# A change to a kernel

A Trainium2 kernel in raw Bass. Each change is traced through the code before it is run; then its result is given, and at the end why.

## The inputs

From the reference program:

~~~python
kernel_name = 'mk_seq_preln_d1_jaxref_r2_18dd4c'
_drawn_inputs = setup_inputs
def setup_inputs(seed: int=0):
    np.random.seed(seed)
    _w = jnp.asarray
    def _L0_attn_setup():
        import jax, jax.numpy as jnp
        import numpy as np
        N_HEADS = 16
        WINDOW = 128
        def _sliding_window_bias(seq_len: int) -> jnp.ndarray:
            i = jnp.arange(seq_len)[:, None]
            j = jnp.arange(seq_len)[None, :]
            allowed = jnp.abs(i - j) <= WINDOW
            return jnp.where(allowed, 0.0, -jnp.inf).astype(jnp.float32)
        key = jax.random.key(seed)
        ks = jax.random.split(key, 6)
        B, S, D = (2, 1024, 512)
        std = 0.02
        x = jax.random.normal(ks[0], (B, S, D), dtype=jnp.float32)
        wq = jax.random.normal(ks[1], (D, D), dtype=jnp.float32) * std
        wk = jax.random.normal(ks[2], (D, D), dtype=jnp.float32) * std
        wv = jax.random.normal(ks[3], (D, D), dtype=jnp.float32) * std
        wo = jax.random.normal(ks[4], (D, D), dtype=jnp.float32) * std
        bq = jnp.zeros((D,), jnp.float32)
        bk = jnp.zeros((D,), jnp.float32)
        bv = jnp.zeros((D,), jnp.float32)
        bo = jnp.zeros((D,), jnp.float32)
        return {'x': x, 'wq': wq, 'bq': bq, 'wk': wk, 'bk': bk, 'wv': wv, 'bv': bv, 'wo': wo, 'bo': bo}
    _L0_attn_in = _L0_attn_setup()
    def _L0_ffn_setup():
        import jax, jax.numpy as jnp
        import numpy as np
        IN_FEATURES = 512
        OUT_FEATURES = 512
        B, S = (8, 2048)
        key = jax.random.key(seed)
        kx, kw = jax.random.split(key)
        x = jax.random.normal(kx, (B, S, IN_FEATURES), dtype=jnp.float32)
        weight = jax.random.normal(kw, (OUT_FEATURES, IN_FEATURES), dtype=jnp.float32) * 0.1
        bias = jnp.zeros((OUT_FEATURES,), dtype=jnp.float32)
        return {'x': x, 'weight': weight, 'bias': bias}
    _L0_ffn_in = _L0_ffn_setup()
    _d = {'L0_attn_x': _L0_attn_in['x'], 'L0_attn_wq': _L0_attn_in['wq'], 'L0_attn_bq': _L0_attn_in['bq'], 'L0_attn_wk': _L0_attn_in['wk'], 'L0_attn_bk': _L0_attn_in['bk'], 'L0_attn_wv': _L0_attn_in['wv'], 'L0_attn_bv': _L0_attn_in['bv'], 'L0_attn_wo': _L0_attn_in['wo'], 'L0_attn_bo': _L0_attn_in['bo'], 'L0_ffn_weight': _L0_ffn_in['weight'], 'L0_ffn_bias': _L0_ffn_in['bias']}
    _x0 = _d['L0_attn_x']
    _d['L0_attn_x'] = jax.random.normal(jax.random.fold_in(jax.random.key(seed), 1), (4, 2048, 512), dtype=_x0.dtype)
    del _x0
    return _d
def setup_inputs(seed=0):
    import zlib
    import numpy as np
    out = dict(_drawn_inputs(seed))
    spreads = {'L0_attn_bq': (0.0, 0.8),
     'L0_attn_bk': (0.0, 0.8),
     'L0_attn_bv': (0.0, 0.1),
     'L0_attn_bo': (0.0, 0.1),
     'L0_ffn_bias': (0.0, 0.1)}
    factors = {'L0_attn_wq': 7.621, 'L0_attn_wk': 7.45, 'L0_attn_wv': 3.438}
    for name, (base, spread) in spreads.items():
        noise = np.random.default_rng([zlib.crc32(name.encode()), seed]).standard_normal(out[name].shape)
        drawn = base * np.exp(spread * noise) if base else spread * noise
        out[name] = jnp.asarray(drawn.astype(out[name].dtype))
    for name, factor in factors.items():
        out[name] = (out[name] * factor).astype(out[name].dtype)
    return out
~~~

## The kernel

This version passes the check below. Parts that the changes do not touch are left out, as marked.

~~~python
from contextlib import ExitStack
import concourse.bass as bass
from concourse import mybir
F32 = mybir.dt.float32
F32R = mybir.dt.float32r
BF16 = mybir.dt.bfloat16
ALU = mybir.AluOpType
ACT = mybir.ActivationFunctionType
AX_X = mybir.AxisListType.X
P = 128
BATCH, SEQ, D = 4, 2048, 512
HEADS = 16
DH = D // HEADS
SCALE = DH ** -0.5
EPS = 1e-5
KT = D // P
GROUPS = D // P
HG = P // DH
ROWS = BATCH * SEQ
BLOCKS = ROWS // P
CB = 4
CHUNKS = BLOCKS // CB
CHUNK = CB * P
SLOTS = CB * GROUPS
RING = 2 * CB
WIN = 3 * P
SEQ_CHUNKS = SEQ // CHUNK
PAIRS = 4
YR = 2 * PAIRS
AHEAD = 4
MASKED = -1e30
FAR = 3e38
ROUND = 1.5 * 2.0 ** 23
QMAX, QMIN = 127.0, -128.0
PLAN = {0: ["Q2"], 1: ["Q3"], 2: ["X0", "O"], 3: ["X1", "V0"], 4: ["X2", "V1"], 5: ["X3", "K0"], 6: ["O"],
        7: ["K1"], 8: ["K2"], 9: ["K3"], 10: ["O"], 11: ["V2"], 12: ["V3"], 13: ["Q0"], 14: ["O"], 15: ["Q1"]}
HEAD = ["wk", "wv", "X0", "X1", "X2", "X3", "wq", "K0", "K1", "K2", "K3", "Q0", "Q1", "wo", "V0", "V1", "V2", "V3"]
HEAD_START = [name for name in HEAD if name[0] != "w"]
WEIGHTS = [name[1] for name in HEAD if name[0] == "w"]
LAST_PLAN = {9: "W0", 11: "W1", 12: "W2", 13: "W3"}
def step_units(first, last):
    out = []
    for s in range(SLOTS):
        for u in PLAN[s]:
            kind, i = u[0], int(u[1:] or 0)
            if kind == "O" and first and s < GROUPS:
                continue
            if last and not (kind == "O" or (kind == "Q" and i >= 2)):
                continue
            out.append((s, kind, i))
        if last and s in LAST_PLAN:
            out.append((s, "W", int(LAST_PLAN[s][1:])))
    return out
FULL = step_units(False, False)
WITH_HI = "X"
HI_FULL = sum(k in WITH_HI for _, k, _ in FULL)
def preln_block_kernel(nc, x, wq, bq, wk, bk, wv, bv, wo, bo, wf, bf, out):
# ... lines 58 to 61 left out
    with ctx:
        def sb(name, shape, dt):
            return ctx.enter_context(nc.sbuf_tensor(name, shape, dt))
        def sem(name):
            return ctx.enter_context(nc.semaphore(name))
# ... lines 67 to 73 left out
        v = sb("v", [P, RING, D], F32)
        probs = sb("probs", [P, 2 * HG, WIN], F32)
        PT_W = HG * WIN + P
        probs_t = sb("probs_t", [P, 2, PT_W], F32)
        att = sb("att", [P, 2, GROUPS, P], F32)
        att_hi = sb("att_hi", [P, GROUPS, P], F32R)
        att_lo = sb("att_lo", [P, GROUPS, P], F32R)
# ... lines 81 to 88 left out
        ident_b = sb("ident_b", [P, P], BF16)
        mask = sb("mask", [P, WIN], BF16)
        neg_max = sb("neg_max", [P, 2 * HG], F32)
        row_sum = sb("row_sum", [P, 2 * HG], F32)
        inv_sum = sb("inv_sum", [P, 2, HG], F32)
        spread = sb("spread", [P, 2, HG, DH], F32)
        bn = sb("bn", [P, 2, 6], F32)
        bn_x1 = sb("bn_x1", [P, 2, 6], F32)
# ... lines 97 to 108 left out
        banks = [ctx.enter_context(nc.psum_tensor(f"bank{i}", [P, 512], F32)) for i in range(8)]
        scores = banks[0:4]
        t_bank = banks[4:6]
        o_bank = banks[6]
        pj = banks[7]
        head_bank = [banks[7], banks[6], banks[5], banks[4]]
# ... lines 115 to 137 left out
        out_even = sem("out_even")
        out_odd = sem("out_odd")
        pv_done = sem("pv_done")
        att_done = sem("att_done")
        att_high = sem("att_high")
        att_low = sem("att_low")
# ... lines 144 to 166 left out
        def count(value):
            return max(value, 0) if isinstance(value, int) else value
        def hold(eng):
            eng.sem_inc(held)
        UNIT0 = len(HEAD_START) - 1
        HI0 = sum(u[0] in WITH_HI for u in HEAD_START)
        def units(c, first, last):
            lst, hi = [], 0
            base = UNIT0 + c * len(FULL) + (1 if first else 0)
            for j, (s, kind, i) in enumerate(step_units(first, last)):
                lst.append((s, kind, i, base + j, HI0 + c * HI_FULL + hi))
                hi += kind in WITH_HI
            return lst
        def out_unit(c, first, last, s):
            return next(u for t, kind, _, u, _ in units(c, first, last) if t == s and kind == "O")
        def steps(eng, step):
            step(0, 0, True, False, 0)
            step(1, 1, False, False, 1)
            with eng.Fori(0, (CHUNKS - 4) // SEQ_CHUNKS) as t:
                for i in range(2, 2 + SEQ_CHUNKS):
                    step(t * SEQ_CHUNKS + i, i % 2, False, False, i % SEQ_CHUNKS)
            step(CHUNKS - 2, 0, False, False, SEQ_CHUNKS - 2)
            step(CHUNKS - 1, 1, False, True, SEQ_CHUNKS - 1)
        def seen(phase, s):
            q = s // GROUPS
            if s < 0:
                phase, q = (phase - 1) % SEQ_CHUNKS, CB - 1
            return (1 if phase == 0 and q == 0 else 0), (2 if phase == SEQ_CHUNKS - 1 and q == CB - 1 else 3)
        END = (0, 2)
        stage = [probs[:, :, :].rearrange("p a b -> p (a b)")[:, 0:KT * D].rearrange("p (t n) -> p t n", t=KT),
                 probs_t[:, :, :].rearrange("p a b -> p (a b)")[:, 0:KT * D].rearrange("p (t n) -> p t n", t=KT)]
        weights = {"q": wq, "k": wk, "v": wv, "o": wo}
        NW = len(weights)
# ... lines 200 to 202 left out
        y_in = [y_in_pair[i // 2][:, i % 2, :] for i in range(YR)]
        y_t = [probs_t[:, :, :].rearrange("p a b -> p (a b)")[:, i * D:(i + 1) * D] for i in range(4)]
        y_base_pair = [v[:, 2 * i:2 * i + 2, :] for i in range(PAIRS)]
        y_base = [v[:, i, :] for i in range(YR)]
        int_rows, int_cols = (att[:, i, :, :].rearrange("p g r -> p (g r)").bitcast(BF16).rearrange("p (i n) -> p i n", i=2)
                              for i in range(2))
        y_bank_t = [scores[i][:, 0:D // 2].bitcast(BF16) for i in range(2)]
        y_bank_m = [scores[2 + i] for i in range(2)]
        def previous_out(c, first, last, q):
            if q > 0:
                if first and q == 1:
                    return 0
                return out_unit(c, first, last, (q - 1) * GROUPS + 2) + 1
            if isinstance(c, int) and c == 0:
                return 0
            if isinstance(c, int) and c == CHUNKS:
                return out_unit(CHUNKS - 1, False, True, SLOTS - 2) + 1
            place = [j for j, (s, kind, _) in enumerate(FULL) if kind == "O"][-1]
            return UNIT0 + (c - 1) * len(FULL) + place + 1
        block = ctx.enter_context(nc.Block())
        @block.sync
        def _(sp):
            def load_x(c):
                sp.dma_start(x_in[:, :, :], x_blocks[:, bass.ds(c * CB, CB), :]).then_inc(x_loaded, 16)
            def load_res(b, parity):
                sp.dma_start(x_res[:, parity, :], x_blocks[:, bass.ds(b, 1), :]).then_inc(res_loaded[parity], 16)
# ... lines 229 to 242 left out
            def load_y(p, i):
                sp.dma_start(y_in_pair[i], out_blocks[:, bass.ds(p * 2, 2), :]).then_inc(y_loaded[i], 16)
            def store_x1(b, parity, done):
                sp.wait_ge(unit_free, done + 1)
                sp.dma_start(out_blocks[:, bass.ds(b, 1), :], x_res[:, parity, :]).then_inc(x1_stored[parity], 16)
            def step(c, half, first, last, phase):
                us = units(c, first, last)
                for s, kind, i, u, _ in us:
                    if kind == "X" and i == CB - 1:
                        sp.wait_ge(unit_done, u + 1)
                        if isinstance(c, int) and c + 2 >= CHUNKS:
                            sp.dma_start(wf_stage[:, :, :], wf.rearrange("(t p) n -> p t n", p=P)).then_inc(wf_loaded, 16)
                        else:
                            load_x(c + 2)
                    if kind == "W" and i == KT - 1:
                        sp.wait_ge(unit_done, u + 1)
                        load_y(0, 0)
                        load_y(1, 1)
                    if kind == "O":
                        q = s // GROUPS
                        parity = (q + 1) % 2
                        b = c * CB - 1 + q
                        store_x1(b, parity, u)
                        if not (first and q == 1):
                            sp.wait_ge(x1_stored[1 - parity], half_count(b, 1 - parity))
                        sp.wait_ge(x1_done, count(b))
                        load_res(b + 1, 1 - parity)
            def half_count(b, parity):
                if isinstance(b, int):
                    return 8 * (b + 1 if parity == 0 else b)
                return b * 8 + (8 if parity == 0 else 0)
            steps(sp, step)
            store_x1(BLOCKS - 1, 1, UNIT0 + (CHUNKS - 1) * len(FULL) + len(step_units(False, True)))
# ... lines 276 to 280 left out
            def store_y(p, i):
                sp.wait_ge(y_done, p * 2 + 2)
                sp.dma_start(out_blocks[:, bass.ds(p * 2, 2), :], y_base_pair[i]).then_inc(y_stored[i], 16)
# ... lines 284 to 296 left out
        def _(pool):
            n_const = 0
            def made(ins):
                nonlocal n_const
                n_const += 1
                ins.then_inc(consts, 1)
            def rstd(k):
                pool.wait_ge(stat_done, (k + 1) * CB)
                hold(pool)
                nc.gpsimd.tensor_scalar(ln_stat[:, :, 1], ln_stat[:, :, 1], EPS, None, ALU.add).then_inc(eps_done, 1)
                pool.wait_ge(eps_done, k + 1)
                nc.gpsimd.tensor_tensor(ln_rstd[:, :], ln_stat[:, :, 1], minus_half[:, :],
                                        ALU.pow).then_inc(rstd_done, 1)
# ... lines 310 to 322 left out
            made(nc.gpsimd.affine_select(out=mask[:, 0:P], in_=mask[:, 0:P], compare_op=ALU.is_ge, fill=MASKED,
                                         base=0, pattern=[[1, P]], channel_multiplier=-1))
            made(nc.gpsimd.affine_select(out=mask[:, 2 * P:WIN], in_=mask[:, 2 * P:WIN], compare_op=ALU.is_ge,
                                         fill=MASKED, base=0, pattern=[[-1, P]], channel_multiplier=1))
            pool.wait_ge(consts, n_const)
            made(nc.gpsimd.tensor_copy(ident_b[:, :], ident[:, :]))
            assert n_const == N_CONST
            def residual(b, parity):
                pool.wait_ge(res_loaded[parity], (b + 2 - parity) * 8 if isinstance(b, int) else b * 8 + (16 - 8 * parity))
                nc.gpsimd.tensor_tensor(x_res[:, parity, :], x_res[:, parity, :], bias_o[:, :],
                                        ALU.add).then_inc(res_ready, 1)
            rstd(1)
            pool.wait_ge(b_loaded, 5 * 16)
            def x1_power(k, lo, n):
                e = bass.ds(k * CB + lo, n)
                pool.wait_ge(stat_kept, k + 1)
                hold(pool)
                nc.gpsimd.tensor_tensor(peak[:, 0, e], stats[:, e, 1], epsilon[:, 0:n], ALU.add).then_inc(x1_var, 1)
                pool.wait_ge(x1_var, k + 1)
                nc.gpsimd.tensor_tensor(rstd1[:, e], peak[:, 0, e], minus_half[:, 0:n], ALU.pow).then_inc(x1_rstd, 1)
            def low(b, parity, u_before):
                pool.wait_ge(att_high, b + 1)
                pool.wait_ge(unit_done, u_before)
                nc.gpsimd.tensor_tensor(att_lo[:, :, :], att[:, parity, :, :], att_hi[:, :, :].bitcast(F32),
                                        ALU.subtract).then_inc(att_low, 1)
            def repeat(n, parity):
                pool.wait_ge(inv_done, n + 1)
                pool.wait_ge(turned, count((n - 1) * HG))
                hold(pool)
                nc.gpsimd.tensor_copy(spread[:, parity, :, :], inv_sum[:, parity, :].unsqueeze(2).to_broadcast([P, HG, DH])
                                      ).then_inc(spread_done, 1)
            def step(c, half, first, last, phase):
                us = units(c, first, last)
                for s in range(SLOTS):
                    q = s // GROUPS
                    if s == 12 and not (isinstance(c, int) and c + 2 >= CHUNKS):
                        rstd(c + 2)
                    if not (first and s == 0):
                        repeat(c * SLOTS + s - 1, (s - 1) % 2)
                    if s % GROUPS == 1 and not (first and q == 0):
                        b = c * CB - 1 + q
                        low(b, (q + 1) % 2, previous_out(c, first, last, q))
                    if s % GROUPS == 0:
                        if not (first and q == 0):
                            residual(c * CB - 1 + q, (q + 1) % 2)
                    if s == 3 and not first:
                        x1_power(c - 1, *((1, CB - 1) if isinstance(c, int) and c == 1 else (0, CB)))
                    if last and s == 7:
                        pool.wait_ge(w_sums, 1)
                        nc.gpsimd.partition_all_reduce(small[:, 1:2], small[:, 0:1], P,
                                                       bass.bass_isa.ReduceOp.add).then_inc(w_sums, 1)
# ... lines 374 to 378 left out
            def biased(i, t):
                pool.wait_ge(y_loaded[i], t * 16 + 16)
                if not isinstance(t, int):
                    pool.wait_ge(y_stored[i], t * 16)
                nc.gpsimd.tensor_tensor(y_base_pair[i], y_in_pair[i], bias_f[:, :].unsqueeze(1).to_broadcast([P, 2, D]),
                                        ALU.add).then_inc(y_biased, 1)
            pool.wait_ge(pv_done, BLOCKS * GROUPS)
            biased(0, 0)
            x1_power(CHUNKS, 0, 1)
# ... lines 388 to 395 left out
        def _(act):
            def high(kind, i, u, hi_no, half, pj=pj):
                act.wait_ge(unit_done, u + 1)
                if kind == "X":
                    nc.scalar.copy(xt_hi[:, :, i * P:(i + 1) * P],
                                   pj[:, :].rearrange("p (t r) -> p t r", t=KT)).then_inc(unit_high, 1)
                else:
                    to, bias = ((queries_t[:, i, :], bias_q) if kind == "Q" else
                                (keys_t[:, i, half * CHUNK:(half + 1) * CHUNK], bias_k))
                    nc.scalar.activation(to, pj[:, :], ACT.Identity, bias=bias[:, i:i + 1]).then_inc(unit_free, 1)
            r = u = hi = 0
            for name in HEAD:
                if name[0] == "w":
                    for t in range(KT):
                        act.wait_ge(w_turned, r + 1)
                        nc.scalar.copy(w_hi[name[1]][:, t, :], scores[r % 4][:, :]).then_inc(w_high, 1)
                        r += 1
                    continue
                if name[0] in WITH_HI:
                    high(name[0], int(name[1:]), u, hi, 0, head_bank[u % 4])
                    hi += 1
                u += 1
            act.wait_ge(consts, N_CONST)
            act.wait_ge(b_loaded, 5 * 16)
            def copy_even(n, parity, h, keys):
                act.wait_ge(turned, n * HG + h + 1)
                if h == 0:
                    act.wait_ge(pv_done, count(n - 1))
                nc.scalar.copy(probs_t[:, parity, h * WIN + keys[0] * P:h * WIN + keys[1] * P],
                               t_bank[0][:, keys[0] * P:keys[1] * P]).then_inc(out_even, 1)
            def slot(n, parity, has_previous, early, keys, keys_before):
                if has_previous:
                    copy_even(n - 1, 1 - parity, 0, keys_before)
                for kind, i, u, hi_no in early:
                    high(kind, i, u, hi_no, None)
                if has_previous:
                    copy_even(n - 1, 1 - parity, 2, keys_before)
                for h in range(HG):
                    j = parity * HG + h
                    act.wait_ge(max_done, n * HG + h + 1)
                    cols = slice(keys[0] * P, keys[1] * P)
                    nc.scalar.activation(probs[:, j, cols], probs[:, j, cols], ACT.Exp, bias=neg_max[:, j:j + 1], scale=-1.0,
                                         accum_out=row_sum[:, j:j + 1]).then_inc(exp_done, 1)
            def att_split(b, parity, u_before):
                act.wait_ge(att_done, (b + 1) * GROUPS)
                act.wait_ge(unit_done, u_before)
                act.wait_ge(att_low, b)
                nc.scalar.copy(att_hi[:, :, :], att[:, parity, :, :]).then_inc(att_high, 1)
            def step(c, half, first, last, phase):
                us = units(c, first, last)
                for s in range(SLOTS):
                    early = [(kind, i, u, hi_no) for t, kind, i, u, hi_no in us if t == s and kind == "X"]
                    slot(c * SLOTS + s, s % 2, not (first and s == 0), early, seen(phase, s), seen(phase, s - 1))
                    q = s // GROUPS
                    if s % GROUPS == 1 and not (first and q == 0):
                        att_split(c * CB - 1 + q, (q + 1) % 2, previous_out(c, first, last, q))
                    for t, kind, i, u, hi_no in us:
                        if t == s and kind in "KQ":
                            high(kind, i, u, hi_no, 1 - half)
            steps(act, step)
            last_slot = BLOCKS * GROUPS - 1
            copy_even(last_slot, last_slot % 2, 0, END)
            copy_even(last_slot, last_slot % 2, 2, END)
            att_split(BLOCKS - 1, 1, previous_out(CHUNKS, False, True, 0))
            def integer(b, i4):
                act.wait_ge(y_round, b + 1)
                act.wait_ge(y_turned, count(b - 1))
                nc.scalar.activation(int_rows[:, i4 % 2, :], y_t[i4], ACT.Relu, bias=unround[:, :]).then_inc(y_int, 1)
            def copy_ints(b, i):
                act.wait_ge(y_turned, b + 1)
                act.wait_ge(y_mm, count(b - 1))
                nc.scalar.activation(int_cols[:, i, :], y_bank_t[i], ACT.Identity, bias=unshift[:, :]).then_inc(y_copied, 1)
            integer(0, 0)
            integer(1, 1)
            copy_ints(0, 0)
            integer(2, 2)
            copy_ints(1, 1)
            integer(3, 3)
            with act.Fori(0, BLOCKS // 4 - 1) as t:
                for i in range(4):
                    copy_ints(t * 4 + i + 2, i % 2)
# ... lines 477 to 480 left out
        def _(dve):
            def block_stats(i, k):
                nc.vector.bn_stats(bn[:, i % 2, :], x_in[:, i, :]).then_inc(bn_done, 1)
                dve.wait_ge(bn_done, k * CB + i + 1)
                hold(dve)
                nc.vector.bn_aggr(ln_stat[:, i, :], bn[:, i % 2, :]).then_inc(stat_done, 1)
            def norm(i, k):
                nc.vector.tensor_scalar(x_in[:, i, :], x_in[:, i, :], ln_stat[:, i, 0:1], ln_rstd[:, i:i + 1],
                                        ALU.subtract, ALU.mult).then_inc(normed, 1)
            dve.wait_ge(x_loaded, 16)
            for i in range(CB):
                block_stats(i, 0)
            def finish(kind, i, u, hi, half, chunk, pj=pj):
                if kind == "X":
                    dve.wait_ge(unit_high, hi + 1)
                    cols = xt_lo[:, :, i * P:(i + 1) * P]
                    nc.vector.tensor_tensor(cols, pj[:, :].rearrange("p (t r) -> p t r", t=KT),
                                            xt_hi[:, :, i * P:(i + 1) * P].bitcast(F32), ALU.subtract).then_inc(unit_free, 1)
                elif kind in "QK":
                    dve.wait_ge(unit_done, u + 1)
                    to, bias = ((queries_t[:, i, :], bias_q) if kind == "Q" else
                                (keys_t[:, i, half * CHUNK:(half + 1) * CHUNK], bias_k))
                    nc.vector.tensor_scalar(to, pj[:, :], bias[:, i:i + 1], None, ALU.add).then_inc(unit_free, 1)
                elif kind == "V":
                    dve.wait_ge(unit_done, u + 1)
                    nc.vector.tensor_tensor(v[:, half * CB + i, :], pj[:, :], bias_v[:, :], ALU.add).then_inc(unit_free, 1)
                elif kind == "W":
                    dve.wait_ge(unit_done, u + 1)
                    nc.vector.tensor_scalar(ternary[:, i, :], pj[:, :], small[:, 3:4], None, ALU.is_lt).then_inc(w_below, 1)
                    dve.wait_ge(w_below, i + 1)
                    nc.vector.scalar_tensor_tensor(out=ternary[:, i, :], in0=pj[:, :], scalar=small[:, 2:3],
                                                   in1=ternary[:, i, :], op0=ALU.is_gt,
                                                   op1=ALU.subtract).then_inc(unit_free, 1)
            def weight_sums():
                dve.wait_ge(wf_loaded, 16)
                nc.vector.tensor_reduce(small[:, 0:1], wf_stage[:, :, :].rearrange("p t n -> p (t n)"), AX_X, ALU.add,
                                        apply_absolute_value=True).then_inc(w_sums, 1)
            def weight_scale():
                dve.wait_ge(w_sums, 2)
                nc.vector.tensor_scalar(small[:, 1:2], small[:, 1:2], 1.0 / (D * D), None, ALU.mult).then_inc(w_scale, 1)
                dve.wait_ge(w_scale, 1)
                nc.vector.tensor_scalar(small[:, 2:3], small[:, 1:2], 0.5, None, ALU.mult).then_inc(w_scale, 1)
                nc.vector.tensor_scalar(small[:, 3:4], small[:, 1:2], -0.5, None, ALU.mult).then_inc(w_scale, 1)
                dve.wait_ge(w_scale, 3)
            def finish_out(q, half, b, u):
                parity = (q + 1) % 2
                stat = x1_stat[:, half, q, :]
                dve.wait_ge(unit_done, u + 1)
                dve.wait_ge(res_ready, b + 1)
                hold(dve)
                nc.vector.tensor_tensor_reduce(out=x_res[:, parity, :], in0=pj[:, :], in1=x_res[:, parity, :], scale=1.0,
                                               scalar=-FAR, op0=ALU.add, op1=ALU.max,
                                               accum_out=stat[:, 2:3]).then_inc(unit_free, 1)
            def x1_stats(q, half, b, u):
                parity = (q + 1) % 2
                stat = x1_stat[:, half, q, :]
                dve.wait_ge(unit_free, u + 1)
                nc.vector.bn_stats(bn_x1[:, parity, :], x_res[:, parity, :]).then_inc(x1_bn, 1)
                nc.vector.tensor_reduce(stat[:, 3:4], x_res[:, parity, :], AX_X, ALU.min).then_inc(x1_bn, 1)
                dve.wait_ge(x1_bn, 2 * b + 1 if isinstance(b, int) else b * 2 + 1)
                hold(dve)
                nc.vector.bn_aggr(stat[:, 0:2], bn_x1[:, parity, :]).then_inc(x1_done, 1)
# ... lines 543 to 557 left out
                    dve.wait_ge(consts, N_CONST)
                finish(name[0], int(name[1:]), u, hi, 0, 0, head_bank[u % 4])
                hi += name[0] in WITH_HI
                u += 1
                if name == "K2":
                    dve.wait_ge(x_loaded, 2 * 16)
                    for i in range(CB):
                        block_stats(i, 1)
            dve.wait_ge(rstd_done, 2)
            for i in range(CB):
                norm(i, 1)
            def copy_odd(n, parity, h, keys):
                dve.wait_ge(turned, n * HG + h + 1)
                if h == 1:
                    dve.wait_ge(pv_done, count(n - 1))
                lo, hi = keys[0] * P, keys[1] * P
                if h == HG - 1:
                    hi = WIN + P
                nc.vector.tensor_copy(probs_t[:, parity, h * WIN + lo:h * WIN + hi], t_bank[1][:, lo:hi]).then_inc(out_odd, 1)
            def invert(n, parity):
                dve.wait_ge(exp_done, (n + 1) * HG)
                nc.vector.reciprocal(inv_sum[:, parity, :],
                                     row_sum[:, parity * HG:(parity + 1) * HG]).then_inc(inv_done, 1)
            def maximum(n, parity, h, keys):
                j = parity * HG + h
                dve.wait_ge(qk_done, n * HG + h + 1)
                dve.wait_ge(turned, count((n - 2) * HG + h + 1))
                hold(dve)
                cols = slice(keys[0] * P, keys[1] * P)
                nc.vector.tensor_tensor_reduce(out=probs[:, j, cols], in0=scores[h][:, cols], in1=mask[:, cols], scale=-SCALE,
                                               scalar=FAR, op0=ALU.add, op1=ALU.min,
                                               accum_out=neg_max[:, j:j + 1]).then_inc(max_done, 1)
            def normalise(n, parity, g, block_parity):
                dve.wait_ge(pv_done, n + 1)
                dve.wait_ge(out_odd, (n + 1) * 2)
                nc.vector.tensor_tensor(att[:, block_parity, g, :], o_bank[:, g * P:(g + 1) * P],
                                        probs_t[:, parity, HG * WIN:PT_W], ALU.mult).then_inc(att_done, 1)
            def step(c, half, first, last, phase):
                us = units(c, first, last)
                for s in range(SLOTS):
                    n, parity, q = c * SLOTS + s, s % 2, s // GROUPS
                    has_previous = not (first and s == 0)
                    keys, keys_before = seen(phase, s), seen(phase, s - 1)
                    if has_previous:
                        invert(n - 1, 1 - parity)
                        copy_odd(n - 1, 1 - parity, 1, keys_before)
                    for t, kind, i, u, hi_no in us:
                        if t == s and kind == "X":
                            finish(kind, i, u, hi_no, 1 - half, c + 1)
                    maximum(n, parity, 0, keys)
                    maximum(n, parity, 1, keys)
                    if has_previous:
                        copy_odd(n - 1, 1 - parity, 3, keys_before)
                    maximum(n, parity, 2, keys)
                    maximum(n, parity, 3, keys)
                    for t, kind, i, u, _ in us:
                        if t == s - 1 and kind == "O":
                            x1_stats(t // GROUPS, half, c * CB - 1 + t // GROUPS, u)
                    no_more = isinstance(c, int) and c + 2 >= CHUNKS
                    if 8 <= s < 12 and not no_more:
                        if s == 8:
                            dve.wait_ge(x_loaded, 16 * 3 + 16 * c if isinstance(c, int) else c * 16 + 48)
                        block_stats(s - 8, c + 2)
                    if s >= 12 and not no_more:
                        if s == 12:
                            dve.wait_ge(rstd_done, c + 3)
                        norm(s - 12, c + 2)
                    if last and s == 6:
                        weight_sums()
                    if last and s == 8:
                        weight_scale()
                    for t, kind, i, u, hi_no in us:
                        if t == s and kind == "O":
                            finish_out(q, half, c * CB - 1 + q, u)
                        elif t == s and kind in "VW":
                            finish(kind, i, u, hi_no, 1 - half, c + 1)
                    if has_previous:
                        normalise(n - 1, 1 - parity, (s - 1) % GROUPS, ((s - 1) // GROUPS) % 2)
                dve.wait_ge(x1_done, c * CB + CB - 1)
                lo = 1 if first else 0
                nc.vector.tensor_copy(stats[:, bass.ds(c * CB + lo, CB - lo), :],
                                      x1_stat[:, half, lo:CB, :]).then_inc(stat_kept, 1)
            steps(dve, step)
            last_slot = BLOCKS * GROUPS - 1
            copy_odd(last_slot, 1, 1, END)
            invert(last_slot, 1)
            copy_odd(last_slot, 1, 3, END)
            normalise(last_slot, 1, GROUPS - 1, 1)
            last_unit = UNIT0 + (CHUNKS - 1) * len(FULL) + len(step_units(False, True))
            finish_out(0, 0, BLOCKS - 1, last_unit)
            x1_stats(0, 0, BLOCKS - 1, last_unit)
            dve.wait_ge(x1_done, BLOCKS)
            nc.vector.tensor_copy(stats[:, BLOCKS, :], x1_stat[:, 0, 0, :]).then_inc(stat_kept, 1)
            dve.wait_ge(stat_kept, CHUNKS + 1)
            dve.wait_ge(x1_rstd, CHUNKS + 1)
            nc.vector.tensor_tensor(peak[:, 0, 1:], stats[:, 1:, 2], stats[:, 1:, 0], ALU.subtract).then_inc(tail, 1)
            nc.vector.tensor_tensor(peak[:, 1, 1:], stats[:, 1:, 0], stats[:, 1:, 3], ALU.subtract).then_inc(tail, 1)
            dve.wait_ge(tail, 2)
            nc.vector.tensor_tensor(peak[:, 0, 1:], peak[:, 0, 1:], peak[:, 1, 1:], ALU.max).then_inc(tail, 1)
            dve.wait_ge(tail, 3)
            nc.vector.tensor_tensor(peak[:, 1, 1:], peak[:, 0, 1:], rstd1[:, 1:], ALU.mult).then_inc(tail, 1)
            dve.wait_ge(tail, 4)
            nc.vector.tensor_reduce(small[:, 4:5], peak[:, 1, 1:], AX_X, ALU.max).then_inc(tail, 1)
            dve.wait_ge(tail_pool, 1)
            nc.vector.tensor_scalar(small[:, 6:7], small[:, 5:6], 1.0 / QMAX, None, ALU.mult).then_inc(tail, 1)
            dve.wait_ge(tail, 6)
            nc.vector.reciprocal(small[:, 7:8], small[:, 6:7]).then_inc(tail, 1)
            nc.vector.tensor_tensor(small[:, 8:9], small[:, 1:2], small[:, 6:7], ALU.mult).then_inc(tail, 1)
            dve.wait_ge(tail, 8)
            nc.vector.tensor_scalar(q_scale[:, 1:], rstd1[:, 1:], small[:, 7:8], None, ALU.mult).then_inc(tail, 1)
            dve.wait_ge(tail, 9)
            def shift(b, i, t):
                dve.wait_ge(y_loaded[i // 2], (t + 1) * 16)
                dve.wait_ge(y_int, count(b - 3))
                nc.vector.tensor_scalar(y_t[i % 4], y_in[i], stats[:, bass.ds(b + 1, 1), 0], q_scale[:, bass.ds(b + 1, 1)],
                                        ALU.subtract, ALU.mult).then_inc(y_shift, 1)
            def round_up(b, i):
                dve.wait_ge(y_shift, b + 1)
                nc.vector.tensor_scalar(y_t[i % 4], y_t[i % 4], ROUND, ROUND + QMAX, ALU.add, ALU.min).then_inc(y_round, 1)
            def result(b, pair, i):
                dve.wait_ge(y_mm, b + 1)
                dve.wait_ge(y_biased, pair + 1)
                nc.vector.scalar_tensor_tensor(out=y_base[i], in0=y_bank_m[i % 2][:, :], scalar=small[:, 8:9],
                                               in1=y_base[i], op0=ALU.mult, op1=ALU.add).then_inc(y_done, 1)
            shift(0, 0, 0)
            round_up(0, 0)
# ... lines 684 to 700 left out
        def _(pe):
            pe.wait_ge(consts, N_IDENT)
            def turn_weight(first_r):
                for r in range(first_r, first_r + KT):
                    i, t = r // KT, r % KT
                    if t == 0:
                        pe.wait_ge(w_loaded[i % 2], 16 * (i // 2 + 1))
                    pe.wait_ge(w_split, count(r - 3))
                    for o in range(KT):
                        last = nc.tensor.transpose(scores[r % 4][:, o * P:(o + 1) * P],
                                                   stage[i % 2][:, o, t * P:(t + 1) * P], ident[:, :])
                    last.then_inc(w_turned, 1)
            def product(dst, stat_hi, stat_lo, mov_hi, mov_lo):
                for t in range(KT):
                    nc.tensor.matmul(dst, stat_hi(t), mov_hi(t), start=(t == 0), stop=False)
                    nc.tensor.matmul(dst, stat_hi(t), mov_lo(t), start=False, stop=False)
                    last = nc.tensor.matmul(dst, stat_lo(t), mov_hi(t), start=False, stop=(t == KT - 1))
                return last
            def unit(kind, i, u, b, chunk, pj=pj, freed=None):
                pe.wait_ge(unit_free, u if freed is None else freed)
                if kind == "X":
                    pe.wait_ge(normed, chunk * CB + i + 1)
                    for t in range(KT):
                        last = nc.tensor.transpose(pj[:, t * P:(t + 1) * P], x_in[:, i, t * P:(t + 1) * P], ident[:, :])
                elif kind in "QK":
                    hi, lo = w_hi[kind.lower()], w_lo[kind.lower()]
                    cols = slice(i * P, (i + 1) * P)
                    last = product(pj[:, :], lambda t: hi[:, t, cols], lambda t: lo[:, t, cols],
                                   lambda t: xt_hi[:, t, :], lambda t: xt_lo[:, t, :])
                elif kind == "V":
                    cols = slice(i * P, (i + 1) * P)
                    last = product(pj[:, :], lambda t: xt_hi[:, t, cols], lambda t: xt_lo[:, t, cols],
                                   lambda t: w_hi["v"][:, t, :], lambda t: w_lo["v"][:, t, :])
                elif kind == "O":
                    pe.wait_ge(att_low, b + 1)
                    last = product(pj[:, :], lambda t: att_hi[:, t, :], lambda t: att_lo[:, t, :],
                                   lambda t: w_hi["o"][:, t, :], lambda t: w_lo["o"][:, t, :])
                elif kind == "W":
                    pe.wait_ge(wf_loaded, 16)
                    for o in range(KT):
                        last = nc.tensor.transpose(pj[:, o * P:(o + 1) * P], wf_stage[:, o, i * P:(i + 1) * P], ident[:, :])
                last.then_inc(unit_done, 1)
            r = u = 0
            for name in HEAD:
# ... lines 745 to 748 left out
                if name[1:] == "0" and name[0] != "X":
                    pe.wait_ge(w_split, KT * (WEIGHTS.index(name[0].lower()) + 1))
                unit(name[0], int(name[1:]), u, None, 0, head_bank[u % 4],
                     count(u - 3) if name[0] == "X" else max(u - 3, CB))
                u += 1
            pe.wait_ge(unit_free, len(HEAD_START))
            def window(q, half, keys):
                slots = [(j, (half * CB + q + j - 1) % RING) for j in range(*keys)]
                pieces = []
                for j, k in slots:
                    if pieces and pieces[-1][1] == k * P:
                        pieces[-1] = (pieces[-1][0], (k + 1) * P, pieces[-1][2])
                    else:
                        pieces.append((k * P, (k + 1) * P, j * P))
                return slots, pieces
            def score(n, c, q, g, half, phase, keys):
                _, pieces = window(q, half, keys)
                rows_q = slice(q * P, (q + 1) * P)
                for h in range(HG):
                    pe.wait_ge(max_done, count((n - 1) * HG + h + 1))
                    part = slice(h * DH, (h + 1) * DH)
                    for j, (lo, hi, at) in enumerate(pieces):
                        last = nc.tensor.matmul(scores[h][:, at:at + hi - lo], queries_t[part, g, rows_q],
                                                keys_t[part, g, lo:hi], start=(j == 0), stop=(j == len(pieces) - 1),
                                                tile_position=(part.start, 0), skip_group_check=True)
                    last.then_inc(qk_done, 1)
            def turn(n, parity, h, keys):
                pe.wait_ge(exp_done, n * HG + h + 1)
                if h % 2 == 0:
                    pe.wait_ge(out_even, n * 2 + h // 2)
                else:
                    pe.wait_ge(out_odd, n * 2 + h // 2)
                for j in range(*keys):
                    last = nc.tensor.transpose(t_bank[h % 2][:, j * P:(j + 1) * P],
                                               probs[:, parity * HG + h, j * P:(j + 1) * P], ident[:, :])
                if h == HG - 1:
                    pe.wait_ge(spread_done, n + 1)
                    last = nc.tensor.transpose(t_bank[1][:, WIN:WIN + P],
                                               spread[:, parity, :, :].rearrange("p h d -> p (h d)"), ident[:, :])
                last.then_inc(turned, 1)
            def attend(n, parity, q, g, half, keys):
                slots, _ = window(q, half, keys)
                pe.wait_ge(out_even, (n + 1) * 2)
                pe.wait_ge(out_odd, (n + 1) * 2)
                pe.wait_ge(att_done, n)
                for j, k in slots:
                    for h in range(HG):
                        col = g * P + h * DH
                        last = nc.tensor.matmul(o_bank[h * DH:(h + 1) * DH, g * P:(g + 1) * P], v[:, k, col:col + DH],
                                                probs_t[:, parity, h * WIN + j * P:h * WIN + (j + 1) * P],
                                                start=(j == keys[0]), stop=(j == keys[1] - 1), tile_position=(0, h * DH),
                                                skip_group_check=True)
                last.then_inc(pv_done, 1)
            def step(c, half, first, last_step, phase):
                us = units(c, first, last_step)
                for s in range(SLOTS):
                    n, parity, q, g = c * SLOTS + s, s % 2, s // GROUPS, s % GROUPS
                    has_previous = not (first and s == 0)
                    if s > 0:
                        q1, g1, half1 = (s - 1) // GROUPS, (s - 1) % GROUPS, half
                    else:
                        q1, g1, half1 = CB - 1, GROUPS - 1, 1 - half
                    keys, keys_before = seen(phase, s), seen(phase, s - 1)
                    if has_previous:
                        turn(n - 1, 1 - parity, 0, keys_before)
                        turn(n - 1, 1 - parity, 1, keys_before)
                    for t, kind, i, u, _ in us:
                        if t == s and kind == "X":
                            unit(kind, i, u, None, c + 1)
                    score(n, c, q, g, half, phase, keys)
                    if has_previous:
                        turn(n - 1, 1 - parity, 2, keys_before)
                        turn(n - 1, 1 - parity, 3, keys_before)
                    for t, kind, i, u, _ in us:
                        if t == s and kind != "X":
                            unit(kind, i, u, c * CB - 1 + q, c + 1)
                    if has_previous:
                        attend(n - 1, 1 - parity, q1, g1, half1, keys_before)
            steps(pe, step)
            last_slot = BLOCKS * GROUPS - 1
            for h in range(HG):
                turn(last_slot, 1, h, END)
            attend(last_slot, 1, CB - 1, GROUPS - 1, 1, END)
            unit("O", 0, UNIT0 + (CHUNKS - 1) * len(FULL) + len(step_units(False, True)), BLOCKS - 1, None)
            def turn_ints(b, j):
                pe.wait_ge(y_int, b + 1)
                pe.wait_ge(y_copied, count(b - 1))
                for t in range(KT):
                    last = nc.tensor.transpose(y_bank_t[j][:, t * P:(t + 1) * P], int_rows[:, j, t * P:(t + 1) * P],
                                               ident_b[:, :])
                last.then_inc(y_turned, 1)
            def multiply(b, j):
                pe.wait_ge(y_copied, b + 1)
                pe.wait_ge(y_done, count(b - 1))
                for t in range(KT):
                    last = nc.tensor.matmul(y_bank_m[j][:, :], int_cols[:, j, t * P:(t + 1) * P], ternary[:, t, :],
                                            start=(t == 0), stop=(t == KT - 1))
                last.then_inc(y_mm, 1)
            for b in range(2):
                turn_ints(b, b)
            multiply(0, 0)
            turn_ints(2, 0)
            multiply(1, 1)
            with pe.Fori(1, BLOCKS // 2 - 1) as t:
                turn_ints(t * 2 + 1, 1)
                multiply(t * 2, 0)
                turn_ints(t * 2 + 2, 0)
                multiply(t * 2 + 1, 1)
            turn_ints(BLOCKS - 1, 1)
            multiply(BLOCKS - 2, 0)
            multiply(BLOCKS - 1, 1)
N_CONST = 10
N_IDENT = 2
_INS = ["L0_attn_x", "L0_attn_wq", "L0_attn_bq", "L0_attn_wk", "L0_attn_bk", "L0_attn_wv", "L0_attn_bv",
        "L0_attn_wo", "L0_attn_bo", "L0_ffn_weight", "L0_ffn_bias"]
_OUT = ((BATCH, SEQ, D), "float32")
def kernel(**inputs):
# ... lines 866 to 871 left out
    for name in _INS:
        a = _np.ascontiguousarray(inputs[name])
        arrays[f"in_{name}_dram"] = a
        args.append(nc.dram_tensor(f"in_{name}_dram", a.shape, _mybir.dt.from_np(a.dtype), kind="ExternalInput").ap())
    shape, dtype = _OUT
    args.append(nc.dram_tensor("out_0_dram", shape, _mybir.dt.from_np(_np.dtype(dtype)), kind="ExternalOutput").ap())
# ... lines 878 to 881 left out
~~~

## The check

Each version is built for the chip and then run in the instruction-level simulator with its race detector on. The run must end, and the outputs must be finite and agree with the reference within bounds. A version can fail by a data race, a semaphore race, a deadlock, NaN or inf, wrong values, a read of memory that it has not written, or a refusal by the build. The simulator fills memory that was never written with NaN and refuses most reads of bytes that still belong to an earlier tile.

## Change 1, to the kernel above

~~~diff
--- before.py
+++ after.py
@@ -437,7 +437,7 @@
                     nc.scalar.activation(probs[:, j, cols], probs[:, j, cols], ACT.Exp, bias=neg_max[:, j:j + 1], scale=-1.0,
                                          accum_out=row_sum[:, j:j + 1]).then_inc(exp_done, 1)
             def att_split(b, parity, u_before):
-                act.wait_ge(att_done, (b + 1) * GROUPS)
+                act.wait_ge(att_done, (b + 1) * (GROUPS // 2))
                 act.wait_ge(unit_done, u_before)
                 act.wait_ge(att_low, b)
                 nc.scalar.copy(att_hi[:, :, :], att[:, parity, :, :]).then_inc(att_high, 1)
@@ -587,11 +587,12 @@
                 nc.vector.tensor_tensor_reduce(out=probs[:, j, cols], in0=scores[h][:, cols], in1=mask[:, cols], scale=-SCALE,
                                                scalar=FAR, op0=ALU.add, op1=ALU.min,
                                                accum_out=neg_max[:, j:j + 1]).then_inc(max_done, 1)
-            def normalise(n, parity, g, block_parity):
-                dve.wait_ge(pv_done, n + 1)
-                dve.wait_ge(out_odd, (n + 1) * 2)
-                nc.vector.tensor_tensor(att[:, block_parity, g, :], o_bank[:, g * P:(g + 1) * P],
-                                        probs_t[:, parity, HG * WIN:PT_W], ALU.mult).then_inc(att_done, 1)
+            def normalise(n, g, block_parity):
+                dve.wait_ge(pv_done, n)
+                dve.wait_ge(out_odd, n * 2)
+                nc.vector.tensor_tensor(att[:, block_parity, g:g + 2, :],
+                                        o_bank[:, g * P:(g + 2) * P].rearrange("p (g r) -> p g r", g=2),
+                                        probs_t[:, :, HG * WIN:PT_W], ALU.mult).then_inc(att_done, 1)
             def step(c, half, first, last, phase):
                 us = units(c, first, last)
                 for s in range(SLOTS):
@@ -631,8 +632,8 @@
                             finish_out(q, half, c * CB - 1 + q, u)
                         elif t == s and kind in "VW":
                             finish(kind, i, u, hi_no, 1 - half, c + 1)
-                    if has_previous:
-                        normalise(n - 1, 1 - parity, (s - 1) % GROUPS, ((s - 1) // GROUPS) % 2)
+                    if has_previous and parity == 0:
+                        normalise(n, (s - 2) % GROUPS, ((s - 2) // GROUPS) % 2)
                 dve.wait_ge(x1_done, c * CB + CB - 1)
                 lo = 1 if first else 0
                 nc.vector.tensor_copy(stats[:, bass.ds(c * CB + lo, CB - lo), :],
@@ -642,7 +643,7 @@
             copy_odd(last_slot, 1, 1, END)
             invert(last_slot, 1)
             copy_odd(last_slot, 1, 3, END)
-            normalise(last_slot, 1, GROUPS - 1, 1)
+            normalise(last_slot + 1, GROUPS - 2, 1)
             last_unit = UNIT0 + (CHUNKS - 1) * len(FULL) + len(step_units(False, True))
             finish_out(0, 0, BLOCKS - 1, last_unit)
             x1_stats(0, 0, BLOCKS - 1, last_unit)
@@ -786,11 +787,12 @@
                     last = nc.tensor.transpose(t_bank[1][:, WIN:WIN + P],
                                                spread[:, parity, :, :].rearrange("p h d -> p (h d)"), ident[:, :])
                 last.then_inc(turned, 1)
-            def attend(n, parity, q, g, half, keys):
+            def attend(n, parity, q, g, half, keys, pairs_before=None):
                 slots, _ = window(q, half, keys)
                 pe.wait_ge(out_even, (n + 1) * 2)
                 pe.wait_ge(out_odd, (n + 1) * 2)
-                pe.wait_ge(att_done, n)
+                if parity == 0:
+                    pe.wait_ge(att_done, pairs_before)
                 for j, k in slots:
                     for h in range(HG):
                         col = g * P + h * DH
@@ -804,10 +806,7 @@
                 for s in range(SLOTS):
                     n, parity, q, g = c * SLOTS + s, s % 2, s // GROUPS, s % GROUPS
                     has_previous = not (first and s == 0)
-                    if s > 0:
-                        q1, g1, half1 = (s - 1) // GROUPS, (s - 1) % GROUPS, half
-                    else:
-                        q1, g1, half1 = CB - 1, GROUPS - 1, 1 - half
+                    q2, half2 = ((s - 2) // GROUPS, half) if s > 0 else (CB - 1, 1 - half)
                     keys, keys_before = seen(phase, s), seen(phase, s - 1)
                     if has_previous:
                         turn(n - 1, 1 - parity, 0, keys_before)
@@ -822,12 +821,14 @@
                     for t, kind, i, u, _ in us:
                         if t == s and kind != "X":
                             unit(kind, i, u, c * CB - 1 + q, c + 1)
-                    if has_previous:
-                        attend(n - 1, 1 - parity, q1, g1, half1, keys_before)
+                    if has_previous and parity == 0:
+                        attend(n - 2, 0, q2, (s - 2) % GROUPS, half2, keys_before, c * (SLOTS // 2) + s // 2 - 1)
+                        attend(n - 1, 1, q2, (s - 1) % GROUPS, half2, keys_before)
             steps(pe, step)
             last_slot = BLOCKS * GROUPS - 1
             for h in range(HG):
                 turn(last_slot, 1, h, END)
+            attend(last_slot - 1, 0, CB - 1, GROUPS - 2, 1, END, BLOCKS * GROUPS // 2 - 1)
             attend(last_slot, 1, CB - 1, GROUPS - 1, 1, END)
             unit("O", 0, UNIT0 + (CHUNKS - 1) * len(FULL) + len(step_units(False, True)), BLOCKS - 1, None)
             def turn_ints(b, j):
~~~

### Trace

1. Hunks in order.
- `att_split`: the threshold on `att_done` goes from `(b + 1) * GROUPS` to `(b + 1) * (GROUPS // 2)`, that is 2 per block.
- `normalise`: handles two slots at once. It reads 256 columns of `o_bank` (bank 6) and both parities of `probs_t` columns 1536:1664, writes `att[:, bp, g:g+2, :]`, and increments `att_done` once.
- DVE `step`: calls it only at even `s`, with `n` as an exclusive bound.
- DVE tail: `normalise(256, 2, 1)`.
- `attend`: waits on `att_done` only when `parity == 0`, at `pairs_before`.
- PE `step`: new `q2, half2`; two attends at even `s`, none at odd `s`.
- PE tail: adds attend 254 ahead of attend 255.

2. Count of `att_done`. The printed waits on it are in `att_split` and `attend`; both are changed. Pair p is slots 2p and 2p+1. Block b has pairs 2b and 2b+1, so all its halves are written at 2b+2 = `(b + 1) * 2`. For b = 0: slots 0,1 are normalised at step s=2 and slots 2,3 at s=4, giving 2; ACT asks at s=5. Block 63: pairs 126 and 127 give 128 = 64·2, the second from the tail. The count agrees. Left-out lines might hold another waiter; none is visible.

3. `pairs_before`. Call at even s: `attend(n - 2, 0, ..., c * (SLOTS // 2) + s // 2 - 1)`. c=0, s=2: slot 0, wait 0. c=0, s=4: slot 2, wait 1. c=1, s=0: slot 14, pair 7, wait 8+0-1 = 7. c=2 in the loop, s=6: slot 36, pair 18, wait 16+3-1 = 18. Tail: slot 254, pair 127, wait 256//2-1 = 127. Each wait demands every earlier pair and not its own, so it neither undercounts nor blocks itself.

4. Indices. s=0: `q2 = CB - 1`, `half2 = 1 - half`, groups `-2 % 4 = 2` and `-1 % 4 = 3`; DVE block parity `(-2 // 4) % 2 = 1`, right for block 3 of the previous chunk. s=2: q 0, groups 0 and 1, parity 0. s=14: q 3, groups 0 and 1, parity 1. Could `keys_before`, made from s-1, be wrong for s-2? For even s both lie in the same group of four, so `seen` returns the same q and the same pair; for s=0 both are negative and take `q = CB - 1` of the previous phase. In phase 0 at s=4 both carry (1, 3). In the tail both carry `END`. Equal everywhere.

5. Is a `probs_t` half overwritten before its delayed attend? `copy_even(m, ...)` with h=0 and `copy_odd(m, ...)` with h=1 wait `pv_done >= m - 1`, meaning slots up to m-2 are attended. m=4 (step 5): slots 2 and 3 were attended at the end of step 4, so `pv_done` is 4 against a need of 3. m=5 (step 6): need 4, value 4, held since step 4. The h=2 and h=3 copies follow on the same queues, and their `turned` counts come from PE turns issued after those copies. The transposed PE reads are guarded.

6. The normalising columns need more care, because the reader is DVE and now reads parity 0 one step later. `copy_odd(m, parity, 3)` extends `hi = WIN + P` and writes columns 1536:1664. For pair (2,3): written at steps 3 and 4, read at the end of step 4 after `dve.wait_ge(out_odd, n * 2)` = 8, which covers `copy_odd(3, 1, 3)`. Next overwrite of parity 0: `copy_odd(4, 0, 3)` in step 5. Is the read finished? That copy waits `turned >= 20`; `turn(4, 0, 3)` waits `spread_done >= 5`, which needs `inv_done >= 5`, from `invert(4, 0)`, issued on DVE behind the normalise. The Trainium skill's PSUM page states that VectorE's queue is strict FIFO, and its VectorE page that the next op starts only once the pipe empties; hence the old read cannot trail the new write. Parity 1 is overwritten only at step 6, later still.

7. Bank 6: can PE write while DVE reads? `normalise` waits `pv_done >= n`, so both attends of the pair have finished, the second `last` being the last matmul of attend n-1. The next PE write there is the parity-0 attend two steps later, held by `att_done`; the parity-1 attend follows it on PE. Between the two attends of a pair nobody reads bank 6. By the Trainium skill's PSUM page, `start` clears the written-bits of the whole bank in the quadrant but not data; attend n-2's groups are complete before attend n-1's `start=(j == keys[0])`, and the columns differ, so the sums stay.

8. Delay against the `v` ring. PE reads slot n-2 one step later than before. V0..V3 at s=3, 4, 11, 12 write `v[:, (1 - half) * CB + i, :]`, chunk c-1's rows. The last reader of chunk c-1's row 3 is block q=0 of chunk c, attended by s=4; V3 is at s=12. Rows 0 to 2 are last read by blocks up to q=3 of c-1, attended at s=0. V0 at s=3 comes after that. The DVE write waits `unit_done` of a PE unit issued after those attends, and matmuls complete in program order. New rows are also ready: block q=3 needs chunk c+1's row 0, made at s=3.

9. `att` reuse. Block b' is first written at s=4q+2, after `pv_done`, hence after the O unit of b'-1 on PE, which waits `att_low >= b'`. So `low(b'-2)` and the ACT split behind it are over. At c=0 the O unit at s=2 is skipped, but blocks 0 and 1 have no predecessor in their halves.

10. Did the dropped odd-slot wait order anything else? `inv_sum`, `spread` and `row_sum` go by `exp_done`, `turned` and `spread_done`. `invert(n)` follows score n on PE, after turn n-2, whose `spread_done` shows `repeat(n-2)` has read. Closed by waits left in place.

11. Cycles. Even step n: DVE's copies of n-1 precede its normalise; PE's O/K/Q/V units precede the attends, and DVE's `finish_out` and `finish` precede the normalise. PE waits at step n only for the normalise of step n-2. `att_split` at s=4q+1 waits for the normalise of step 4q. Tail: at step 14 attends 252 and 253 bring `pv_done` to 254, which is what copies of slot 255 need; step 15 attends nothing; then 254 and 255, then normalise with `pv_done` 256 and `out_odd` 512. No cycle appears.

12. Operands. Output [128,2,128]; in0 `o_bank[:, g*P:(g+2)*P]` rearranged to [128,2,128]; in1 `probs_t[:, :, 1536:1664]` [128,2,128], parity 0 against the even g. One PSUM input and one SBUF input, fp32, all from partition 0: within VectorE's limit of one tensor input from PSUM.

13. Tail aliases: `y_base` over `v` is entered after Pool's `pv_done >= 256`. `y_t` over `probs_t` is written by DVE after the last normalise and the `tail` waits. `int_rows` over `att` is written after `y_round`. All still follow the moved accesses.

14. Weighing: no fault was found. The riskiest access is the read of parity 0's normalising columns one step later, closed by `pe.wait_ge(spread_done, n + 1)` through `invert` on the same FIFO. The forecast is a pass, with residual doubt only about left-out lines.

Verdict before the run: it passes the check (chance of passing: 93 in 100).

### Result

The version passed the check. It also gave the right result on a Trainium2 chip.

## Why change 1 passed

A near version failed with a data race:

~~~text
PsumBankConflict: PSUM bank conflict (core 0): PE WRITE(bank6) and the earlier DVE READ(bank6) both use PSUM bank 6, partitions 0-31, and nothing orders them: the earlier instruction is DVE instruction #86 and engine PE is only synchronized with DVE instructions through #81.
Prior Instruction I-5230 : DVE TensorTensor wait:S[out_odd]>=2 out=[dt.float32@att_set:[[1024, 128], [1, 128]]] in=[dt.float32@bank6_set:[[512, 128], [1, 128]], dt.float32@probs_t_set+1536:[[3328, 128], [1, 128]]] op=AluOpType.mult  update:S[att_done]++1
[cut]
~~~

From that version to this one (the hunks that bear on the fault; 2 others are left out):

~~~diff
--- before.py
+++ after.py
@@ -588,9 +588,10 @@
                                                scalar=FAR, op0=ALU.add, op1=ALU.min,
                                                accum_out=neg_max[:, j:j + 1]).then_inc(max_done, 1)
-            def normalise(n, parity, g, block_parity):
-                dve.wait_ge(pv_done, n + 1)
-                dve.wait_ge(out_odd, (n + 1) * 2)
-                nc.vector.tensor_tensor(att[:, block_parity, g, :], o_bank[:, g * P:(g + 1) * P],
-                                        probs_t[:, parity, HG * WIN:PT_W], ALU.mult).then_inc(att_done, 1)
+            def normalise(n, g, block_parity):
+                dve.wait_ge(pv_done, n)
+                dve.wait_ge(out_odd, n * 2)
+                nc.vector.tensor_tensor(att[:, block_parity, g:g + 2, :],
+                                        o_bank[:, g * P:(g + 2) * P].rearrange("p (g r) -> p g r", g=2),
+                                        probs_t[:, :, HG * WIN:PT_W], ALU.mult).then_inc(att_done, 1)
             def step(c, half, first, last, phase):
                 us = units(c, first, last)
@@ -633,6 +634,5 @@
                             finish(kind, i, u, hi_no, 1 - half, c + 1)
                     if has_previous and parity == 0:
-                        normalise(n - 2, 0, (s - 2) % GROUPS, ((s - 2) // GROUPS) % 2)
-                        normalise(n - 1, 1, (s - 1) % GROUPS, ((s - 1) // GROUPS) % 2)
+                        normalise(n, (s - 2) % GROUPS, ((s - 2) // GROUPS) % 2)
                 dve.wait_ge(x1_done, c * CB + CB - 1)
                 lo = 1 if first else 0
@@ -644,6 +644,5 @@
             invert(last_slot, 1)
             copy_odd(last_slot, 1, 3, END)
-            normalise(last_slot - 1, 0, GROUPS - 2, 1)
-            normalise(last_slot, 1, GROUPS - 1, 1)
+            normalise(last_slot + 1, GROUPS - 2, 1)
             last_unit = UNIT0 + (CHUNKS - 1) * len(FULL) + len(step_units(False, True))
             finish_out(0, 0, BLOCKS - 1, last_unit)
@@ -789,10 +788,10 @@
                                                spread[:, parity, :, :].rearrange("p h d -> p (h d)"), ident[:, :])
                 last.then_inc(turned, 1)
-            def attend(n, parity, q, g, half, keys):
+            def attend(n, parity, q, g, half, keys, pairs_before=None):
                 slots, _ = window(q, half, keys)
                 pe.wait_ge(out_even, (n + 1) * 2)
                 pe.wait_ge(out_odd, (n + 1) * 2)
                 if parity == 0:
-                    pe.wait_ge(att_done, n)
+                    pe.wait_ge(att_done, pairs_before)
                 for j, k in slots:
                     for h in range(HG):
@@ -824,5 +823,5 @@
                             unit(kind, i, u, c * CB - 1 + q, c + 1)
                     if has_previous and parity == 0:
-                        attend(n - 2, 0, q2, (s - 2) % GROUPS, half2, keys_before)
+                        attend(n - 2, 0, q2, (s - 2) % GROUPS, half2, keys_before, c * (SLOTS // 2) + s // 2 - 1)
                         attend(n - 1, 1, q2, (s - 1) % GROUPS, half2, keys_before)
             steps(pe, step)
~~~

The tightest place is bank 6 within one pair. PE writes slot n-2's columns, then slot n-1's, and the second `attend` has no `att_done` wait because `if parity == 0:` skips it. So no DVE read may fall between the two. `dve.wait_ge(pv_done, n)`, with `n` exclusive, keeps it right: at step 2 it asks for 2, so both attends have finished before the single 256-column read. The next write, `attend(2, 0, ...)` at step 4, waits for `att_done` 1, and the parity-1 attend follows it on PE.

The near version read each slot separately. Its `normalise(n - 2, 0, ...)` waited `pv_done` n + 1 in its own slot number, 1 for slot 0, while `attend(n - 1, 1, ...)` waited for no read. Its message fits: the DVE read has `wait:S[out_odd]>=2`, `probs_t_set+1536` and 128 columns of bank 6, which is slot 0. The PE write is not printed; it is likely slot 1's attend. The columns differ, yet the bank and partitions 0-31 are shared.

The rule, from the message and the Trainium skill's PSUM page: two engines on one bank and quadrant must be ordered, whatever the columns.

The trace in hindsight. The forecast was right. Step 7 decided it: the wait for `pv_done >= n` and "Between the two attends of a pair nobody reads bank 6" name exactly what the near version breaks. Step 6 is false in "the next op starts only once the pipe empties": the VectorE page adds that an op which is not held starts earlier. The FIFO and the `spread_done` chain it cites carry the ordering, and the run reports no race there. Step 14 ranks that chain as riskiest, though the near version's run shows bank 6 failing. Step 2's remark about another `att_done` waiter in left-out lines is settled by the pass. The counts in steps 2, 3, 5 and 11 recount correctly: 128, 127, 4 against 3, and 254.

To carry over. When two PE writes to one PSUM bank are paired under a single wait, check that the reader's semaphore threshold covers the second write, even if the reader takes only the first write's columns.
